# A change to a kernel

A Trainium2 kernel in raw Bass. Each change is traced through the code before it is run; then its result is given, and at the end why.

## The inputs

From the reference program:

~~~python
kernel_name = 'mk_sandwich_d1_jaxref_r4_9d0476'
~~~

The reference program's inputs, by name, type and shape:

~~~text
L0_attn_x: float32 [4, 1024, 256]
L0_attn_W_dq: float32 [64, 256]
L0_attn_W_uq: float32 [256, 64]
L0_attn_W_dkv: float32 [64, 256]
L0_attn_W_uk: float32 [256, 64]
L0_attn_W_uv: float32 [256, 64]
L0_attn_W_o: float32 [256, 256]
L0_ffn_Wg: float32 [256, 8]
L0_ffn_gamma: float32 [8, 256]
L0_ffn_beta: float32 [8, 256]
L0_ffn_W1: float32 [8, 256, 1024]
L0_ffn_b1: float32 [8, 1024]
L0_ffn_W2: float32 [8, 1024, 256]
L0_ffn_b2: float32 [8, 256]
~~~

## The kernel

This version passes the check below. Parts that the changes do not touch are left out, as marked.

~~~python
from contextlib import ExitStack
import numpy as np
import concourse.bass as bass
from concourse import mybir
F32 = mybir.dt.float32
F32R = mybir.dt.float32r
BF16 = mybir.dt.bfloat16
ALU = mybir.AluOpType
ACT = mybir.ActivationFunctionType
AX = mybir.AxisListType
P = 128
B, T, C = 4, 1024, 256
N = B * T
NH, HS, KVL = 16, 16, 64
CT = C // P
CH = 512
NCH = T // CH
TC = CH // P
TB = T // P
GH = 4
NG = NH // GH
KR = 3 * HS
KM = KR + 2
VW = HS + 1
LN_EPS = 1e-5
SCRATCH = "Internal"
def settle(eng, passed):
    eng.sem_inc(passed, 1)
class Store:
    def __init__(self, nc, ctx, tag):
        self.nc, self.ctx, self.tag = nc, ctx, tag
    def sb(self, name, shape, dt=F32):
        return self.ctx.enter_context(self.nc.sbuf_tensor(f"{self.tag}_{name}", shape, dt))
    def ps(self, name, shape, dt=F32):
        return self.ctx.enter_context(self.nc.psum_tensor(f"{self.tag}_{name}", shape, dt))
    def sem(self, name):
        return self.ctx.enter_context(self.nc.semaphore(f"{self.tag}_{name}"))
NSL = NG
E, F = 8, 1024
HALF_W = C * F // P
# ... lines 41 to 54 stand in the diff
    loaded, qg, kg = slots["loaded"][slot], slots["q"][slot], slots["k"][slot]
    qs, ks = (d[n][bass.ds(b + g // NG, 1)].rearrange("o k c t -> (o k) c t") for n in ("qs", "ks"))
    for h in range(GH):
# ... lines 58 to 64 stand in the diff
    sp.dma_start(slots["v"][slot][:], d["vs"][bass.ds(b * NG + g, 1)].rearrange("o p k w -> (o p) k w")
                 ).then_inc(loaded, 16)
def project(nc, d, keep, slots):
    with ExitStack() as ctx:
        s = Store(nc, ctx, "proj")
        ident = keep["ident"]
        wz = s.sb("wz", [P, CT, P])
        wdq = s.sb("wdq", [KVL, C])
        wuqT = s.sb("wuqT", [P, C])
        wuq = s.sb("wuq", [P, CT, KVL])
        wuk = s.sb("wuk", [P, CT, KVL])
        wuv = s.sb("wuv", [P, CT, KVL])
        woT = s.sb("woT", [P, CT, C])
        amat = s.sb("amat", [KVL, KVL])
        kvw = s.sb("kvw", [P, 2, C])
        x = s.sb("x", [P, 2, TC, C])
# ... lines 81 to 91 left out
        rows01 = s.sb("rows01", [2, 2, 2 * T], F32R)
# ... lines 93 to 96 left out
        w_in = s.sem("w_in")
        x_in = [s.sem(f"x_in{u}") for u in range(2)]
        a_made, a_kept, kv_made, kv_kept = (s.sem(n) for n in ("a_made", "a_kept", "kv_made", "kv_kept"))
        stats_done, mv_done, veps_done, rstd_done, xn_done = (
            s.sem(n) for n in ("stats_done", "mv_done", "veps_done", "rstd_done", "xn_done"))
        consts = s.sem("consts")
        xT_made, xT_kept, z_made, z_kept = (s.sem(n) for n in ("xT_made", "xT_kept", "z_made", "z_kept"))
        qk_made, hi_done, lo_done = (s.sem(n) for n in ("qk_made", "hi_done", "lo_done"))
        v_made, v_kept = s.sem("v_made"), s.sem("v_kept")
        rows_made, rows_stored = s.sem("rows_made"), s.sem("rows_stored")
        stored = [s.sem(f"stored{u}") for u in range(2)]
        PER = 16 * (4 + NG)
        NC = B * NCH
        def exists(c):
            return not isinstance(c, int) or c < NC
        with nc.Block() as block:
            @block.sync
            def _(sp):
                for dst, src in ((ident[:], d["ident"]),
                                 (wuq[:], d["wuq"].rearrange("(k p) m -> p k m", p=P)),
                                 (wuk[:], d["wuk"].rearrange("(k p) m -> p k m", p=P)),
                                 (wuv[:], d["wuv"].rearrange("(k p) m -> p k m", p=P)),
# ... lines 119 to 125 stand in the diff
                for k in range(2):
                    sp.dma_start(d["rows01"][k].rearrange("p h t -> p (h t)"), rows01[:, k].bitcast(F32)
                                 ).then_inc(rows_stored, 16)
                def store(b):
                    for u in range(2):
                        c = b * 2 + u
                        cols = slice(u * CH, (u + 1) * CH)
                        for m, name in ((0, "qs"), (2, "ks")):
                            dst = d[name][bass.ds(b, 1)].rearrange("o k (m p) t -> (o k) p m t", p=P)
# ... lines 135 to 139 left out
                        for g in range(NG):
                            vs = d["vs"][bass.ds(b * NG + g, 1)].rearrange("o p k w -> (o p) k w")
                            sp.dma_start(vs[:, u * TC:(u + 1) * TC, :],
                                         v[:, u, :, g * GH:(g + 1) * GH, :].rearrange("p k h w -> p k (h w)")
                                         ).then_inc(stored[u], 16)
                with sp.Fori(0, B - 1) as b:
                    store(b)
# ... lines 147 to 152 stand in the diff
                for u in range(2):
                    sp.wait_ge(stored[u], PER * B + 1)
            @block.gpsimd
            def _(pool):
                def load(c, u):
                    pool.dma_start(x[:, u], d["x"][bass.ds(c * CH, CH), :].rearrange("(k p) c -> p k c", p=P)
                                   ).then_inc(x_in[u], 16)
                def deviation(c, u):
                    pool.wait_ge(mv_done, c * TC + TC)
                    settle(pool, keep["passed"])
                    pool.tensor_scalar(veps[:, u], mv[:, u, :, 1], LN_EPS, None, ALU.add).then_inc(veps_done, 1)
                    pool.wait_ge(veps_done, c + 1)
                    pool.tensor_tensor(rstd[:, u], veps[:, u], mhalf[:], ALU.pow).then_inc(rstd_done, 1)
# ... lines 166 to 172 stand in the diff
                pool.memset(rows01[:, 0].bitcast(F32), 0.0).then_inc(rows_made, 1)
                pool.memset(rows01[:, 1].bitcast(F32), 1.0).then_inc(rows_made, 1)
                with pool.Fori(0, B - 1) as b:
# ... lines 176 to 181 left out
            def _(dve):
                def moments(c, u, n):
                    dve.wait_ge(x_in[u], n * 16)
                    settle(dve, keep["passed"])
                    for t in range(TC):
                        dve.bn_stats(stats[:, u, t], x[:, u, t]).then_inc(stats_done, 1)
                    dve.wait_ge(stats_done, c * TC + TC)
                    settle(dve, keep["passed"])
                    for t in range(TC):
                        dve.bn_aggr(mv[:, u, t], stats[:, u, t]).then_inc(mv_done, 1)
                def normalise(c, u):
                    dve.wait_ge(rstd_done, c + 1)
                    if not (isinstance(c, int) and c < 2):
                        dve.wait_ge(xT_made, c - 1)
                    for t in range(TC):
# ... lines 197 to 202 stand in the diff
                normalise(0, 0)
                dve.wait_ge(a_made, 1)
                dve.tensor_copy(amat[:], psZ[0:KVL, 0:KVL]).then_inc(a_kept, 1)
                normalise(1, 1)
                dve.wait_ge(kv_made, 1)
                dve.tensor_copy(kvw[KVL:P], psQ[KVL:P, 0:2, 0:C]).then_inc(kv_kept, 1)
# ... lines 209 to 223 left out
            def _(act):
                act.nop().then_inc(z_kept, 1)
                act.nop().then_inc(v_kept, 2)
                for u in range(2):
                    act.nop().then_inc(stored[u], 1)
# ... lines 229 to 235 stand in the diff
                        c = b * 2 + u
                        act.wait_ge(z_made, c + 1)
                        act.activation(z[:, u], psZ[:], ACT.Copy).then_inc(z_kept, 1)
# ... lines 239 to 241 left out
                        for m in range(4):
                            act.wait_ge(qk_made, c * 4 + m + 1)
                            act.activation(hi[:, u, m], psQ[:, m], ACT.Copy).then_inc(hi_done, 1)
                            if m % 2 == 1:
                                act.wait_ge(v_made, c * 2 + m // 2 + 1)
                                for t in range(m - 1, m + 1):
                                    act.activation(v[:, u, t, :, 0:HS], psV[:, t % 2].rearrange("p (h w) -> p h w", h=NH),
# ... lines 249 to 253 left out
            def _(pe):
                def turn(c, u):
                    pe.wait_ge(xn_done, c + 1)
                    if not (isinstance(c, int) and c == 0):
                        pe.wait_ge(xT_kept, c)
                    for t in range(TC):
                        for k in range(CT):
# ... lines 261 to 267 stand in the diff
                for k in range(CT):
                    pe.matmul(psQ[KVL:P, 1, 0:C], wuv[:, k], woT[:, k], start=(k == 0), stop=(k == CT - 1))
                pe.wait_ge(a_kept, 1)
                pe.matmul(psQ[KVL:P, 0, 0:C], amat[:], wdq[:], start=True, stop=True).then_inc(kv_made, 1)
                turn(0, 0)
                pe.wait_ge(kv_kept, 1)
                def body(b):
                    for u in range(2):
# ... lines 276 to 278 left out
                        for k in range(CT):
                            ins = pe.matmul(psZ[:], wz[:, k], xnT[:, u, k], start=(k == 0), stop=(k == CT - 1))
                        ins.then_inc(z_made, 1)
                        if exists(c + 1):
                            turn(c + 1, 1 - u)
# ... lines 284 to 296 left out
BLOCKS = [(c, j) for c in range(NCH) for j in range((c + 1) * TC)]
STEPS = [(c, j, p) for c, j in BLOCKS for p in range(2)]
NB, NS = len(BLOCKS), len(STEPS)
NPT = 4
DIAG = [n for n, (c, j) in enumerate(BLOCKS) if j >= c * TC]
def max_units():
# ... lines 303 to 309 left out
    for i in range(2, TB):
        for h in range(GH):
            add((h,), ((i, 0, min(CH, (i + 1) * P), i),))
        if i == 5:
            for e in range(2):
                add((e, e + 2), ((i, CH, 2 * P, 4 + i),))
        if i > 5:
            for h in range(GH):
                add((h,), ((i, CH, (i - 3) * P, 4 + i),))
    return out
UNITS = max_units()
NU = len(UNITS)
HALF = NU // 4 * 2
NBK = 3
# ... lines 324 to 342 stand in the diff
assert JOBS % NBK == 0 and NB % NPT == 0
# ... lines 344 to 350 stand in the diff
        qg, kg, vg, loaded = slots["q"], slots["k"], slots["v"], slots["loaded"]
        pt = s.sb("pt", [P, NPT, GH, CH])
        pm = s.sb("pm", [P, 2, TB + TC, GH])
        nh = s.sb("nh", [P, GH, 2, TB], F32R)
        mt = s.sb("mt", [GH * 2 * TB, P], F32R)
        ot = s.sb("ot", [P, CH])
        sums = s.sb("sums", [P, 2, TC, GH, VW])
        rec = s.sb("rec", [P, 2, TC, GH])
        minus = s.sb("minus", [P, TC, GH])
        onesb = s.sb("onesb", [1, CH], BF16)
        zeros = s.sb("zeros", [P, C])
        raw = s.sb("raw", [P, HALF_W])
        raw_hi = s.sb("raw_hi", [P, HALF_W], F32R)
        blank_rows = NT * XT // (B * NG)
        assert blank_rows % P == 0
        ps_s = [s.ps(f"ps_s{i}", [P, 2, CH]) for i in range(2)]
# ... lines 367 to 373 stand in the diff
        bank_read = [s.sem(f"bank_read{i}") for i in range(NBK)]
        raw_in, split_hi, split_lo, split_out = (s.sem(n) for n in ("raw_in", "split_hi", "split_lo", "split_out"))
        pm_done, nh_hi, nh_done = (s.sem(n) for n in ("pm_done", "nh_hi", "nh_done"))
        def at(b, g, per, more):
            return b * (NG * per) + (g * per + more)
        def ahead(b, g, n):
            return not isinstance(b, int) or b * NG + g + n < B * NG
        first = [("unit", 0, m) for m in range(NU)] + [("unit", 1, m) for m in range(HALF)]
        first[NU + 6:NU + 6] = [("turn", 0, 0), ("turn", 0, 1)]
        def numbered(b):
            out, n = [], len(first)
            for g in range(NG):
                steps = []
                for k in range(NS):
                    here = [j for j in AFTER[k] if ahead(b, g, j[1])]
                    steps.append([(j, n + i) for i, j in enumerate(here)])
                    n += len(here)
                out.append(steps)
            return out, n
        def turns(b, n):
            return b * (JOBS * NG // NBK) + n // NBK
        with nc.Block() as block:
            @block.sync
            def _(sp):
                def max_rows(g, b, n):
                    sp.wait_ge(bank_read[n % NBK], turns(b, n) + 1)
                    slot = g % NSL
                    for h in range(GH):
                        r = 64 * (h % 2) + KR
                        sp.dma_start(qg[slot][r:r + 2, h // 2, :].bitcast(F32).rearrange("k (t q) -> k t q", q=P),
                                     mt[h * 2 * TB:(h + 1) * 2 * TB, :].bitcast(F32)).then_inc(m_in[slot], 16)
# ... lines 405 to 410 stand in the diff
                def fetch_raw(expert, which):
                    if which == 0:
                        sp.dma_start(raw[:].rearrange("p (k f) -> p k f", k=CT),
                                     d["w1"][bass.ds(expert, 1)].rearrange("o (k p) f -> (o p) k f", p=P)).then_inc(raw_in, 16)
                    else:
                        sp.dma_start(raw[:].rearrange("p (k c) -> p k c", c=C),
                                     d["w2"][bass.ds(expert, 1)].rearrange("o (k p) c -> (o p) k c", p=P)).then_inc(raw_in, 16)
                def keep_split(b, g):
                    sp.wait_ge(split_lo, at(b, g, 2, 2))
                    halves = d["ws"][bass.ds(b * (NG // 2) + g // 2, 1), g % 2]
# ... lines 421 to 426 left out
                max_rows(0, 0, first.index(("turn", 0, 0)))
                sp.wait_ge(started, 2)
                def body(b):
                    for g, steps in enumerate(numbered(b)[0]):
                        if ahead(b, g, 3):
                            sp.wait_ge(pv_done, at(b, g, NB, NPT))
                            load_group(sp, d, slots, b, g + 3)
                        if ahead(b, g, 1):
                            max_rows(g + 1, b, turn_job(steps))
                        keep_split(b, g)
# ... lines 437 to 456 stand in the diff
                    pool.wait_ge(y_done, at(b, g, 2, c + 1))
                    half = 1 - c
                    dst = y[:, b * NG + g + c, half * TC:(half + 1) * TC, :].rearrange("p t (h w) -> p t h w", h=GH)
                    got = sums[:, c]
                    pool.tensor_tensor(rec[:, c], got[:, :, :, HS], minus[:], ALU.pow).then_inc(rec_done, 1)
                    pool.wait_ge(rec_done, at(b, g, 2, c + 1))
                    pool.tensor_tensor(dst, got[:, :, :, 0:HS], rec[:, c].unsqueeze(3).to_broadcast([P, TC, GH, HS]),
                                       ALU.mult).then_inc(y_done, 1)
                def clear(b, g, blk):
                    c, j = BLOCKS[blk]
                    off = (j - c * TC) * P
                    square = pt[:, blk % NPT, :, off:off + P]
                    pool.wait_ge(ex_done, at(b, g, NS, 2 * blk + 2 + 2))
                    pool.affine_select(square, square, [[0, GH], [1, P]], ALU.is_ge, 0.0, base=0,
                                       channel_multiplier=-1).then_inc(masked, 1)
                def split(b, g):
                    pool.wait_ge(raw_in, at(b, g, 16, 16))
                    for n in range(2):
                        part = slice(n * HALF_W // 2, (n + 1) * HALF_W // 2)
                        pool.tensor_copy(raw_hi[:, part], raw[:, part]).then_inc(split_hi, 1)
                    for n in range(2):
                        part = slice(n * HALF_W // 2, (n + 1) * HALF_W // 2)
# ... lines 479 to 481 left out
                for b in range(B):
                    steps, after = numbered(b)
                    for g in range(NG):
                        for k, step in enumerate(steps[g]):
                            if k == TB:
                                split(b, g)
                            for what, n in step:
# ... lines 489 to 494 left out
            def _(pe):
                pe.nop().then_inc(pv_done, NPT)
                pe.wait_ge(started, 1)
                pe.matmul(ps_o[:], onesb[:, 0:P], onesb[:], start=True, stop=True)
# ... lines 499 to 531 stand in the diff
                    pe.wait_ge(nh_done, at(b, g, 1, 1))
                    settle(pe, keep["passed"])
                    return pe.transpose(out[0:GH * 2 * TB, 0:P], nh[:].rearrange("p h k t -> p (h k t)").bitcast(F32), ident[:])
                def turn_out(b, g, c, out):
                    pe.wait_ge(ot_done, at(b, g, 2, c + 1))
                    for t in range(TC):
                        ins = pe.transpose(out[:, t * P:(t + 1) * P], ot[:, t * P:(t + 1) * P], ident[:])
# ... lines 539 to 550 stand in the diff
                    slot, out = g % NSL, ps_s[k % 2]
                    if k == 0:
                        pe.wait_ge(m_in[slot], at(b, g // NSL * NSL, 16, 64))
# ... lines 554 to 562 stand in the diff
                    slot = g % NSL
                    if blk in DIAG:
                        pe.wait_ge(masked, at(b, g, len(DIAG), DIAG.index(blk) + 1))
                    else:
                        pe.wait_ge(ex_done, at(b, g, NS, 2 * blk + 2 + 2))
                    if j == 0:
                        pe.wait_ge(ot_done, at(b, g, 2, 1 + c))
                    off = max(0, (j - c * TC) * P)
                    for h in range(GH):
                        ins = pe.matmul(ps_o[32 * h:32 * h + VW, off:CH], vg[slot][:, j, h * VW:(h + 1) * VW],
                                        pt[:, blk % NPT, h, off:CH], start=(j == 0), stop=(j == (c + 1) * TC - 1))
                    ins.then_inc(pv_done, 1)
                jobs(0, 0, [(what, n) for n, what in enumerate(first)])
                def body(b):
                    for g, steps in enumerate(numbered(b)[0]):
                        for k in range(NS):
# ... lines 579 to 593 left out
            def _(act):
                act.nop().then_inc(ex_done, 2)
                act.nop().then_inc(y_done, 2)
                def fill_mt(b, g, half, n, at_b):
                    act.wait_ge(bank_made[n % NBK], turns(at_b, n) + 1)
                    if half == 1:
                        act.nop().then_inc(bank_read[n % NBK], 1)
                        return
                    if not (isinstance(b, int) and b * NG + g == 0):
                        act.wait_ge(m_in[(g - 1) % NSL], at(b, (g - 1) // NSL * NSL, 16, 64))
                    act.activation(mt[:], ps_m[n % NBK][0:GH * 2 * TB, 0:P], ACT.Copy).then_inc(bank_read[n % NBK], 1)
                def keep_out(b, g, c):
                    act.wait_ge(pv_done, at(b, g, NB, NPT + TC * c))
                    act.activation(ot[:], ps_o[:], ACT.Copy).then_inc(ot_done, 1)
                def keep_sums(b, g, c, n):
                    act.wait_ge(bank_made[n % NBK], turns(b, n) + 1)
                    act.wait_ge(y_done, at(b, g, 2, c + 1))
                    got = ps_m[n % NBK][:].rearrange("p (t h w) -> p t h w", t=TC, h=GH)
                    act.activation(sums[:, c], got[:, :, :, 0:VW], ACT.Copy).then_inc(bank_read[n % NBK], 1)
# ... lines 613 to 615 left out
                def body(b):
                    for g, steps in enumerate(numbered(b)[0]):
                        for k, (c, j, p) in enumerate(STEPS):
                            blk = k // 2
                            act.wait_ge(st_made, at(b, g, NS, k + 1))
                            act.wait_ge(pv_done, at(b, g, NB, blk + 1))
                            off = max(0, (j - c * TC) * P)
                            act.activation(pt[:, blk % NPT, 2 * p:2 * p + 2, off:CH], ps_s[k % 2][:, :, off:CH],
                                           ACT.Exp, scale=HS ** -0.5).then_inc(ex_done, 1)
# ... lines 625 to 639 left out
            def _(dve):
                def unit(b, g, m, src):
                    heads, pieces = UNITS[m]
                    _, _, keys, place = pieces[0]
                    h, src = heads[0], src[:, 0:unit_keys(m)]
                    if len(pieces) > 1:
                        return dve.tensor_reduce(pm[:, g % 2, 0:TB + 1:TB, h:h + 3:2],
                                                 src.rearrange("p (s h k) -> p s h k", h=2, k=keys), AX.X, ALU.max)
                    if len(heads) > 1:
                        return dve.tensor_reduce(pm[:, g % 2, place, h:h + 3:2],
                                                 src.rearrange("p (h k) -> p h k", k=keys), AX.X, ALU.max)
                    return dve.tensor_reduce(pm[:, g % 2, place, h:h + 1], src, AX.X, ALU.max)
                def negate(b, g, n, at_b, stage):
                    q = pm[:, g % 2]
                    if stage == 0:
                        for i in range(n - NBK, n):
                            dve.wait_ge(bank_read[i % NBK], turns(at_b, i) + 1)
                        dve.tensor_tensor(q[:, TC:TB], q[:, TC:TB], q[:, TB:TB + TC], ALU.max).then_inc(pm_done, 1)
# ... lines 658 to 666 left out
                def job(b, g, what, n):
                    kind, more, m = what
# ... lines 669 to 671 left out
                    dve.wait_ge(bank_made[bank], turns(b, n) + 1)
                    unit(b, g + more, m, ps_m[bank]).then_inc(bank_read[bank], 1)
# ... lines 674 to 688 left out
K = 2
# ... lines 690 to 694 left out
TILES = N // P
def route(nc, d, keep):
    with ExitStack() as ctx:
        s = Store(nc, ctx, "route")
        ident = keep["ident"]
        y, xf = keep["y"], keep["xf"]
        wgt, slot, base = keep["wgt"], keep["slot"], keep["base"]
# ... lines 702 to 715 left out
        before = s.sb("before", [P, P], BF16)
# ... lines 717 to 724 left out
        which = s.sb("which", [P, K, TB])
        pick = s.sb("pick", [P, K, TB, E])
        taken = s.sb("taken", [P, TB, E], BF16)
        part = s.sb("part", [P, E])
# ... lines 729 to 734 left out
        zeros = s.sb("zeros", [P, C])
# ... lines 736 to 745 left out
        de = s.sb("de", [P, TILES])
# ... lines 747 to 753 left out
        ps_g = s.ps("ps_g", [P, TB, E])
        ps_r = s.ps("ps_r", [P, TB, E])
        ps_n = s.ps("ps_n", [P, E])
# ... lines 757 to 762 stand in the diff
        turned, turn_kept, gated, ranked, weights_in, slots_in, gb_made = (
            s.sem(n) for n in ("turned", "turn_kept", "gated", "ranked", "weights_in", "slots_in", "gb_made"))
        exp_done, scattered, picked, owned, xf_kept, root_done = (
            s.sem(n) for n in ("exp_done", "scattered", "picked", "owned", "xf_kept", "root_done"))
        counting, counted, pad_known, padded, rows_known = (
            s.sem(n) for n in ("counting", "counted", "pad_known", "padded", "rows_known"))
        def tile(buf, b, t):
            return buf[:, bass.ds(b * TB + t, 1), :].rearrange("p o c -> p (o c)")
        def head_tile(b, t):
            return y[:, bass.ds(b * NG + 1, NG), t, :]
        def by_group(buf, t):
            return buf[:, t].rearrange("p (g w) -> p g w", g=NG)
        with nc.Block() as block:
            @block.sync
            def _(sp):
                for dst, src in ((wg[:], d["wg"].rearrange("(k p) e -> p k e", p=P)), (before[:], d["before"]),
# ... lines 779 to 784 stand in the diff
                for e in range(E):
                    row = sp.value_load(pad[0:1, e:e + 1], min_val=e * CAP, max_val=e * CAP + N)
                    sp.dma_start(d["xs"][bass.ds(row, XT), :].rearrange("(k p) c -> p k c", p=P),
                                 zeros[:].unsqueeze(1).to_broadcast([P, XT // P, C])).then_inc(padded, 16)
                sp.wait_ge(padded, 16 * E)
            @block.gpsimd
            def _(pool):
                pool.memset(mhalf[:], -0.5).then_inc(consts, 1)
                pool.memset(ones[:], 1.0).then_inc(consts, 1)
                pool.memset(ones_sq[:], 1.0).then_inc(consts, 1)
                pool.memset(zeros[:], 0.0).then_inc(consts, 1)
                for which, w in enumerate((w1, w2)):
                    for part in range(2):
                        pool.dma_start(w[part][:].bitcast(F32).rearrange("p k f -> p (k f)"), d["ws"][0, which, part]
                                       ).then_inc(keep["w_in0"], 16)
                pool.wait_ge(consts, 4)
# ... lines 801 to 827 left out
                pool.wait_ge(scattered, 16 * K * TILES)
            @block.vector
            def _(dve):
                dve.wait_ge(consts, 3)
                def moments(n, src, call):
                    settle(dve, keep["passed"])
                    for t in range(TB):
                        dve.bn_stats(stats[:, n, t], src(t)).then_inc(stat, 1)
                    dve.wait_ge(stat, call * TB + TB)
                    settle(dve, keep["passed"])
# ... lines 838 to 843 stand in the diff
                                          by_group(yn, t), ALU.add).then_inc(x1_done, 1)
                    dve.wait_ge(x1_done, b * TB + TB)
                def normalise(b, call):
# ... lines 847 to 853 left out
                def pick_experts(b):
                    n = 0
                    def then(ins):
                        nonlocal n
                        n += 1
                        ins.then_inc(step, 1)
                        dve.wait_ge(step, b * STEPS_B + (n + START))
# ... lines 861 to 883 left out
                    dve.tensor_copy(slot[:, :, bass.ds(b * TB, TB)], slot_f[:]).then_inc(slots_in, 1)
# ... lines 885 to 905 left out
                dve.memset(total[:], 0.0).then_inc(step, 1)
                dve.tensor_scalar(efirst[:], ei[:], float(CAP), None, ALU.mult).then_inc(step, 1)
                dve.wait_ge(step, START)
# ... lines 909 to 915 left out
                def then(ins):
                    nonlocal n
                    n += 1
                    ins.then_inc(step, 1)
                    dve.wait_ge(step, n)
# ... lines 921 to 961 left out
            def _(act):
# ... lines 963 to 970 left out
                def keep_batch(b, call):
# ... lines 972 to 982 left out
                    act.activation(xf[:, bass.ds(b * TB, TB), :], xb[:], ACT.Copy).then_inc(xf_kept, 1)
# ... lines 984 to 992 left out
            def _(pe):
# ... lines 994 to 1025 left out
def experts(nc, d, keep):
    with ExitStack() as ctx:
        s = Store(nc, ctx, "moe")
        ident, base, gb = keep["ident"], keep["base"], keep["gb"]
# ... lines 1030 to 1033 left out
        rows = s.sb("rows", [P, 2, C])
# ... lines 1035 to 1043 left out
        w_in, w_used = [keep["w_in0"], s.sem("w_in1")], s.sem("w_used")
        b_in = [s.sem(f"b_in{r}") for r in range(2)]
        rows_in, turned, xg_done, xh_done, xl_done, h_made, hf_done, hh_done, hl_done, up_done, out_made, o_done, stored = (
            s.sem(n) for n in ("rows_in", "turned", "xg_done", "xh_done", "xl_done", "h_made", "hf_done", "hh_done", "hl_done",
                               "up_done", "out_made", "o_done", "stored"))
        b_used = s.sem("b_used")
        pieces = ((0, 0), (0, 1), (1, 0))
# ... lines 1051 to 1060 left out
        with nc.Block() as block:
            @block.sync
            def _(sp):
# ... lines 1064 to 1066 left out
                def fetch(slots):
                    sp.dma_start(rows[:], slots).then_inc(rows_in, 16)
# ... lines 1069 to 1073 left out
                def tile(r, i):
                    ahead = tile_slots(i + 2)
                    sp.wait_ge(turned, i + 2)
                    fetch(ahead)
                    sp.wait_ge(o_done, i * 2 + 4)
                    sp.dma_start(d["ys"][bass.ds(i * XT, XT), :].rearrange("(k p) c -> p k c", p=P), o[:]
                                 ).then_inc(stored, 16)
# ... lines 1081 to 1087 left out
            def _(pool):
# ... lines 1089 to 1108 left out
            def _(pe):
                pe.nop().then_inc(w_used, 2)
                pe.nop().then_inc(up_done, 1)
                def turn(n):
# ... lines 1113 to 1119 left out
                def tile(r, i):
                    pe.wait_ge(xl_done, i + 1)
                    for f in range(FT):
                        pe.wait_ge(hf_done, i * FT + (f + 1))
                        n = 0
                        for k in range(CT):
                            for a, m in pieces:
                                ins = pe.matmul(ps_h[f % NHB][:], w1[r][a][:, k, f * P:(f + 1) * P], xT[m][:, k],
                                                start=(n == 0), stop=(n == 3 * CT - 1))
                                n += 1
                        ins.then_inc(h_made, 1)
                    turn(i + 2)
                    pe.wait_ge(o_done, i * 2 + 2)
                    for f in range(FT):
                        pe.wait_ge(hl_done, i * FT + (f + 1 + NHB))
                        for t in range(XT // P):
                            for a, m in pieces:
                                ins = pe.matmul(ps_o[t][:], hT[a][:, f, t * P:(t + 1) * P], w2[r][m][:, f],
                                                start=(f == 0 and (a, m) == pieces[0]),
                                                stop=(f == FT - 1 and (a, m) == pieces[-1]))
                    ins.then_inc(out_made, 1)
# ... lines 1141 to 1143 left out
                def leave(last):
                    pe.wait_ge(out_made, last)
# ... lines 1146 to 1148 left out
            def _(act):
# ... lines 1150 to 1159 left out
                def tile(r, i):
                    for f in range(FT):
                        act.wait_ge(h_made, i * FT + (f + 1))
                        act.wait_ge(hl_done, i * FT + (f + 1))
                        act.activation(hf[:, f % NHB], ps_h[f % NHB][:], ACT.Relu, bias=b1[r][:, f:f + 1]).then_inc(hf_done, 1)
                    feed(bass.ds(i + 1, 1), i + 2)
# ... lines 1166 to 1170 left out
            def _(dve):
# ... lines 1172 to 1178 left out
                def tile(r, i):
                    for f in range(FT):
                        dve.wait_ge(hf_done, i * FT + (f + 1 + NHB))
                        dve.tensor_copy(hT[0][:, f], hf[:, f % NHB]).then_inc(hh_done, 1)
                        dve.wait_ge(hh_done, i * FT + (f + 1))
                        dve.tensor_tensor(hT[1][:, f], hf[:, f % NHB], hT[0][:, f], ALU.subtract).then_inc(hl_done, 1)
                    feed(i + 2)
                    dve.wait_ge(out_made, i + 1)
                    dve.wait_ge(stored, i * 16 + 1)
                    for t in range(XT // P):
                        dve.tensor_tensor(o[:, t], ps_o[t][:], b2[r][:], ALU.add).then_inc(o_done, 1)
                def leave(last):
                    dve.wait_ge(o_done, last * 2 + 2)
# ... lines 1192 to 1196 left out
def combine(nc, d, keep):
    with ExitStack() as ctx:
        s = Store(nc, ctx, "comb")
        y, xf, wgt, slot = keep["y"], keep["xf"], keep["wgt"], keep["out_slot"]
# ... lines 1201 to 1213 left out
        gathered = [s.sem(f"gathered{q}") for q in range(NQ)]
        consts, w0, w1, w2, st, ag, ve, rt, rs, zd, done, stored = (
            s.sem(n) for n in ("consts", "w0", "w1", "w2", "st", "ag", "ve", "rt", "rs", "zd", "done", "stored"))
        def part(q):
            return range(ENDS[q], ENDS[q + 1])
        with nc.Block() as block:
            @block.gpsimd
            def _(pool):
                pool.memset(mhalf[:], -0.5).then_inc(consts, 1)
                pool.wait_ge(consts, 1)
# ... lines 1224 to 1242 left out
            def _(act):
                for t in range(TILES):
                    act.activation(acc[:, t], xf[:, t], ACT.Identity, scale=wgt[:, 2, t:t + 1]).then_inc(w0, 1)
# ... lines 1246 to 1251 left out
            def _(dve):
                def attention(q):
                    for t in part(q):
# ... lines 1255 to 1257 left out
                        dve.tensor_tensor(z, z, y[:, b * NG + 1:(b + 1) * NG + 1, t % TB, :], ALU.add).then_inc(done, 1)
                for q in range(NQ):
# ... lines 1260 to 1268 left out
                    for t in part(q):
                        dve.wait_ge(w2, t + 1)
                        dve.bn_stats(stats[:, t], acc[:, t]).then_inc(st, 1)
                    for t in part(q):
# ... lines 1273 to 1279 left out
            def _(sp):
                for q in range(NQ):
                    sp.wait_ge(done, ENDS[q + 1])
# ... lines 1283 to 1302 stand in the diff
        keep["base"] = s.sb("base", [P, E + 1], mybir.dt.int32)
        keep["tile_row"] = s.sb("tile_row", [1, NT + 2], mybir.dt.int32)
        keep["gb"] = s.sb("gb", [P, 2, CT, NT + 2])
        with ExitStack() as inner:
            w = Store(nc, inner, "weights")
            keep["w_in0"] = w.sem("in0")
            keep["w1_0"] = [w.sb(f"w1_0{p}", [P, CT, F], F32R) for p in "hl"]
            keep["w2_0"] = [w.sb(f"w2_0{p}", [P, FT, C], F32R) for p in "hl"]
            route(nc, d, keep)
            experts(nc, d, keep)
        combine(nc, d, keep)
def kernel(**inputs):
    import concourse.bacc as bacc
# ... lines 1316 to 1337 stand in the diff
        "etile": (np.arange(E, dtype=np.float32) * (CAP // XT)).reshape(E, 1),
        "gamma": w["gamma"], "beta": w["beta"], "w1": w["W1"], "w2": w["W2"],
        "b1": w["b1"].reshape(E, FT, P).transpose(2, 0, 1), "b2": w["b2"],
# ... lines 1341 to 1343 left out
    for name in _INS:
        arrays[name] = np.ascontiguousarray(arrays[name])
        d[name] = nc.dram_tensor(f"in_{name}", arrays[name].shape, mybir.dt.from_np(arrays[name].dtype),
                                 kind="ExternalInput").ap()
    d["qs"] = nc.dram_tensor("qs", (B, 2, NH * HS, T), F32, kind=SCRATCH).ap()
    d["ks"] = nc.dram_tensor("ks", (B, 2, NH * HS, T), F32, kind=SCRATCH).ap()
    d["vs"] = nc.dram_tensor("vs", (B * NG, P, TB, GH * VW), F32, kind=SCRATCH).ap()
    d["ws"] = nc.dram_tensor("ws", (E, 2, 2, P, HALF_W), F32, kind=SCRATCH).ap()
    d["rows01"] = nc.dram_tensor("rows01", (2, 2, 2, T), F32, kind=SCRATCH).ap()
    d["xs"] = nc.dram_tensor("xs", (E * CAP, C), F32, kind=SCRATCH).ap()
# ... lines 1354 to 1358 left out
~~~

## The check

Each version is built for the chip and then run in the instruction-level simulator with its race detector on. The run must end, and the outputs must be finite and agree with the reference within bounds. A version can fail by a data race, a semaphore race, a deadlock, NaN or inf, wrong values, a read of memory that it has not written, or a refusal by the build. The simulator fills memory that was never written with NaN and refuses most reads of bytes that still belong to an earlier tile.

## Change 1, to the kernel above

~~~diff
--- before.py
+++ after.py
@@ -41,14 +41,15 @@
 assert B * NG == 2 * E
 def add_slot(slots, s, g):
     slots["q"].append(s.sb(f"q{g}", [P, 2, T], F32R))
-    slots["k"].append(s.sb(f"k{g}", [P, 2, T], F32R))
+    slots["k"].append(s.sb(f"k{g}", [P, GH, T], F32R))
     slots["v"].append(s.sb(f"v{g}", [P, TB, GH * VW]))
     slots["loaded"].append(s.sem(f"loaded{g}"))
+    slots["init"].append(s.sem(f"init{g}"))
 LOADS = 16 * (4 * GH + 3) // NSL
 ONES = 16 * 2
 def load_ones(sp, d, slots, slot):
     for e in range(2):
-        sp.dma_start(slots["k"][slot][64 * e + KR:64 * e + KM].bitcast(F32), d["rows01"][1]
+        sp.dma_start(slots["k"][slot][64 * e + KR:64 * e + KM, e::2, :].bitcast(F32), d["rows01"][1]
                      ).then_inc(slots["loaded"][slot], 16)
 def load_group(sp, d, slots, b, g):
     slot = g % NSL
@@ -58,7 +59,7 @@
         head = g % NG * GH + h
         r, c = 64 * (h % 2), slice(head * HS, (head + 1) * HS)
         for dst, src in ((qg[r:r + HS, h // 2, :], qs[0, c]), (qg[r + HS:r + KR, h // 2, :], qs[:, c]),
-                         (kg[r:r + 2 * HS, h // 2, :], ks[:, c]), (kg[r + 2 * HS:r + KR, h // 2, :], ks[0, c])):
+                         (kg[r:r + 2 * HS, h, :], ks[:, c]), (kg[r + 2 * HS:r + KR, h, :], ks[0, c])):
             sp.dma_start(dst.bitcast(F32), src).then_inc(loaded, 16)
     for e in range(2):
         sp.dma_start(qg[64 * e + KR:64 * e + KM].bitcast(F32), d["rows01"][0]).then_inc(loaded, 16)
@@ -119,7 +120,7 @@
                                  (woT[:], d["woT"].rearrange("(k p) m -> p k m", p=P)),
                                  (wdq[:], d["wdq"]),
                                  (wz[:], d["wz"].rearrange("(k p) m -> p k m", p=P)),
-                                 (wuqT[0:KVL], d["wuqT"]), (keep["pick"][:], d["pick"]),
+                                 (wuqT[0:KVL], d["wuqT"]), (keep["identb"][:], d["identb"]),
                                  (keep["future"][:], d["future"])):
                     sp.dma_start(dst, src).then_inc(w_in, 16)
                 sp.wait_ge(rows_made, 2)
@@ -147,6 +148,7 @@
                 sp.wait_ge(rows_stored, 32)
                 for u in range(2):
                     sp.wait_ge(stored[u], PER + 1)
+                sp.wait_ge(slots["init"][0], 1)
                 load_ones(sp, d, slots, 0)
                 load_group(sp, d, slots, 0, 0)
                 store(B - 1)
@@ -166,7 +168,8 @@
                 load(0, 0)
                 load(1, 1)
                 for n, (dst, value) in enumerate(((mhalf[:], -0.5), (kvw[0:KVL], 0.0), (wuqT[KVL:P], 0.0),
-                                                  (v[:, :, :, :, HS:VW], 1.0))):
+                                                  (v[:, :, :, :, HS:VW], 1.0),
+                                                  (slots["q"][0][:].bitcast(F32), 0.0))):
                     pool.memset(dst, value).then_inc(consts, 1)
                     pool.wait_ge(consts, n + 1)
                 deviation(0, 0)
@@ -197,6 +200,7 @@
                         ins = dve.tensor_scalar(xn[:, u, t], x[:, u, t], mv[:, u, t, 0:1], rstd[:, u, t:t + 1],
                                                 ALU.subtract, ALU.mult)
                     ins.then_inc(xn_done, 1)
+                dve.memset(slots["k"][0][:].bitcast(F32), 0.0).then_inc(slots["init"][0], 1)
                 dve.nop().then_inc(lo_done, 4)
                 moments(0, 0, 1)
                 moments(1, 1, 1)
@@ -229,7 +233,7 @@
                 def keep_xT(c, u):
                     act.wait_ge(xT_made, c + 1)
                     act.activation(xnT[:, u], psX[:], ACT.Copy).then_inc(xT_kept, 1)
-                act.wait_ge(consts, 4)
+                act.wait_ge(consts, 5)
                 keep_xT(0, 0)
                 def body(b):
                     for u in range(2):
@@ -261,7 +265,7 @@
                             ins = pe.transpose(psX[:, k, t * P:(t + 1) * P], xn[:, u, t, k * P:(k + 1) * P], ident[:])
                     ins.then_inc(xT_made, 1)
                 pe.wait_ge(w_in, 16 * 10)
-                pe.wait_ge(consts, 4)
+                pe.wait_ge(consts, 5)
                 for k in range(CT):
                     ins = pe.matmul(psZ[0:KVL, 0:KVL], wuq[:, k], wuk[:, k], start=(k == 0), stop=(k == CT - 1))
                 ins.then_inc(a_made, 1)
@@ -324,19 +328,28 @@
 def unit_keys(m):
     heads, pieces = UNITS[m]
     return len(heads) * sum(keys for _, _, keys, _ in pieces)
+MATMUL, VALUES, SWITCH, MASK = 0.235 / CH, 0.44 / CH, 0.2, 0.125
+def past(k):
+    c, j, _ = STEPS[k]
+    return max(0, (j - c * TC) * P)
 def bank_jobs():
-    work = [("unit", 1, m) for m in range(HALF, NU, 2)] + [("unit", 2, m) for m in range(0, HALF, 2)]
-    cost = [2 * unit_keys(m) + 128 for _, _, m in work]
-    width = [CH - max(0, (j - c * TC) * P) + 96 for c, j, _ in STEPS]
+    work = [("unit", 1, m) for m in range(HALF, NU)] + [("unit", 2, m) for m in range(HALF)]
+    cost = [unit_keys(m) * MATMUL + len(UNITS[m][0]) * MASK * any(k0 + keys == (i + 1) * P for i, k0, keys, _ in UNITS[m][1])
+            for _, _, m in work]
+    taken = [2 * (CH - past(k)) * MATMUL for k in range(NS)]
+    for k in range(1, NS, 4):
+        taken[k] += SWITCH + sum((CH - past(2 * (blk % NB))) * VALUES for blk in (k // 2 - 2, k // 2 - 1))
+    even = (sum(taken) + sum(cost)) / NS
+    room = [max(0, even - t) for t in taken]
     out, step, done = [[] for _ in STEPS], 0, 0
-    for (kind, more, m), c in zip(work, cost):
-        while step < NS - 1 and (done + c / 2) / sum(cost) > sum(width[:step + 1]) / sum(width):
+    for job, c in zip(work, cost):
+        while step < NS - 1 and (done + c / 2) / sum(cost) > sum(room[:step + 1]) / sum(room):
             step += 1
-        out[step] += [(kind, more, m), (kind, more, m + 1)]
+        out[step].append(job)
         done += c
     out[5] += [("out", 0, 0)]
     out[13] += [("out", 0, 1)]
-    out[17] += [("turn", 1, 0), ("turn", 1, 1)]
+    out[16] += [("turn", 1, 0), ("turn", 1, 1)]
     return out
 AFTER = bank_jobs()
 JOBS = sum(len(x) for x in AFTER)
@@ -344,7 +357,7 @@
 def attend(nc, d, keep, slots):
     with ExitStack() as ctx:
         s = Store(nc, ctx, "att")
-        ident, pick, future = keep["ident"], keep["pick"], keep["future"]
+        ident, identb, future = keep["ident"], keep["identb"], keep["future"]
         y = keep["y"]
         for g in range(1, NSL):
             add_slot(slots, s, g)
@@ -367,7 +380,7 @@
         ps_m = [s.ps(f"ps_m{i}", [P, CH]) for i in range(NBK)]
         ps_o = s.ps("ps_o", [P, CH])
         m_in = [s.sem(f"m_in{g}") for g in range(NSL)]
-        started, masked, xf_in, blank = s.sem("started"), s.sem("masked"), s.sem("xf_in"), s.sem("blank")
+        started, masked, blank = s.sem("started"), s.sem("masked"), s.sem("blank")
         st_made, ex_done, pv_done, ot_done, rec_done, y_done = (
             s.sem(n) for n in ("st_made", "ex_done", "pv_done", "ot_done", "rec_done", "y_done"))
         bank_made = [s.sem(f"bank_made{i}") for i in range(NBK)]
@@ -405,6 +418,7 @@
                 def turn_job(steps):
                     return next(n for step in steps for what, n in step if what == ("turn", 1, 0))
                 for g in range(1, NSL):
+                    sp.wait_ge(slots["init"][g], 2)
                     load_ones(sp, d, slots, g)
                     if g < 3:
                         load_group(sp, d, slots, 0, g)
@@ -437,20 +451,18 @@
                         sp.dma_start(d["ys"][bass.ds(b * (NG * blank_rows) + g * blank_rows, blank_rows), :]
                                      .rearrange("(p k) c -> p k c", p=P),
                                      zeros[:].unsqueeze(1).to_broadcast([P, blank_rows // P, C])).then_inc(blank, 16)
-                        if g == 1:
-                            sp.dma_start(keep["xf"][:, bass.ds(b * TB, TB)],
-                                         d["x"][bass.ds(b * T, T), :].rearrange("(k p) c -> p k c", p=P)
-                                         ).then_inc(xf_in, 16)
                 with sp.Fori(0, B - 1) as b:
                     body(b)
                 body(B - 1)
-                sp.wait_ge(xf_in, 16 * B)
                 sp.wait_ge(blank, 16 * B * NG)
             @block.gpsimd
             def _(pool):
                 pool.memset(onesb[:], 1.0).then_inc(started, 1)
                 pool.memset(zeros[:], 0.0).then_inc(started, 1)
                 pool.memset(minus[:], -1.0).then_inc(started, 1)
+                for g in range(1, NSL):
+                    pool.memset(qg[g][:].bitcast(F32), 0.0).then_inc(slots["init"][g], 1)
+                    pool.memset(kg[g][:].bitcast(F32), 0.0).then_inc(slots["init"][g], 1)
                 pool.wait_ge(started, 3)
                 def divide(b, g, c, n):
                     pool.wait_ge(bank_read[n % NBK], turns(b, n) + 1)
@@ -499,33 +511,21 @@
                 def free(b, n):
                     if not (isinstance(b, int) and n < NBK):
                         pe.wait_ge(bank_read[n % NBK], turns(b, n))
-                def units(b, g, m, n):
-                    pieces = UNITS[m][1]
+                def unit(b, g, m, out):
+                    heads, pieces = UNITS[m]
                     slot = g % NSL
                     if m == 0:
                         pe.wait_ge(loaded[slot], at(b, g // NSL * NSL, LOADS, NSL * LOADS + ONES))
-                    at_col, last = 0, [None, None]
+                    end = 0
                     for i, k0, keys, _ in pieces:
-                        for pair in range(len(UNITS[m][0])):
+                        for h in heads:
                             diag = k0 + keys == (i + 1) * P
-                            end = at_col + keys
-                            for e in range(2):
-                                h = UNITS[m + e][0][pair]
-                                rows = slice(64 * e, 64 * e + KM)
-                                if at_col == 0:
-                                    free(b, n + e)
-                                last[e] = pe.matmul(ps_m[(n + e) % NBK][:, at_col:end], qg[slot][rows, h // 2, i * P:(i + 1) * P],
-                                                    kg[slot][rows, h // 2, k0:k0 + keys], start=True, stop=not diag)
+                            ins = pe.matmul(out[:, end:end + keys], qg[slot][:, h // 2, i * P:(i + 1) * P],
+                                            kg[slot][:, h, k0:k0 + keys], start=True, stop=not diag)
+                            end += keys
                             if diag:
-                                for z in range(2):
-                                    for e in range(2):
-                                        rows = slice(64 * e, 64 * e + 64)
-                                        col = end - P + z * (P // 2)
-                                        last[e] = pe.matmul(ps_m[(n + e) % NBK][:, col:col + P // 2], pick[rows, z], future[rows, z],
-                                                            start=False, stop=z == 1)
-                            at_col = end
-                    for e in range(2):
-                        last[e].then_inc(bank_made[(n + e) % NBK], 1)
+                                ins = pe.matmul(out[:, end - P:end], identb[:], future[:], start=False, stop=True)
+                    return ins
                 def max_turn(b, g, half, out):
                     if half == 1:
                         return pe.nop()
@@ -539,12 +539,8 @@
                     return ins
                 def jobs(b, g, todo):
                     for (kind, more, m), n in todo:
-                        if kind == "unit":
-                            if m % 2 == 0:
-                                units(b, g + more, m, n)
-                            continue
                         free(b, n)
-                        do = {"turn": max_turn, "out": turn_out}[kind]
+                        do = {"unit": unit, "turn": max_turn, "out": turn_out}[kind]
                         do(b, g + more, m, ps_m[n % NBK]).then_inc(bank_made[n % NBK], 1)
                 def scores(b, g, k):
                     c, j, p = STEPS[k]
@@ -554,9 +550,8 @@
                     pe.wait_ge(ex_done, at(b, g, NS, k + 1))
                     off = max(0, (j - c * TC) * P)
                     for e in range(2):
-                        rows = slice(64 * e, 64 * e + KM)
-                        ins = pe.matmul(out[:, e, off:CH], kg[slot][rows, p, j * P:(j + 1) * P],
-                                        qg[slot][rows, p, c * CH + off:(c + 1) * CH], start=True, stop=True)
+                        ins = pe.matmul(out[:, e, off:CH], kg[slot][:, 2 * p + e, j * P:(j + 1) * P],
+                                        qg[slot][:, p, c * CH + off:(c + 1) * CH], start=True, stop=True)
                     ins.then_inc(st_made, 1)
                 def values(b, g, blk):
                     c, j = BLOCKS[blk]
@@ -757,6 +752,7 @@
         ps_t = s.ps("ps_t", [1, NT + 2])
         ps_b = s.ps("ps_b", [P, 2, CT, NT + 2])
         c_in, consts = s.sem("c_in"), s.sem("consts")
+        xf_in = s.sem("xf_in")
         stat, aggr, rs, step = s.sem("stat"), s.sem("aggr"), s.sem("rs"), s.sem("step")
         ve_done, yn_done, x1_done, xf_done, xh_done = (
             s.sem(n) for n in ("ve_done", "yn_done", "x1_done", "xf_done", "xh_done"))
@@ -779,6 +775,9 @@
                                  (ei[:], d["ei"]), (ti[:], d["ti"]), (gam[:, 0], d["gamma"]), (gam[:, 1], d["beta"]),
                                  (etile[:], d["etile"])):
                     sp.dma_start(dst, src).then_inc(c_in, 16)
+                for b in range(B):
+                    sp.dma_start(xf[:, b * TB:(b + 1) * TB], d["x"][b * T:(b + 1) * T, :].rearrange("(k p) c -> p k c", p=P)
+                                 ).then_inc(xf_in, 16)
                 sp.wait_ge(consts, 4)
                 sp.wait_ge(pad_known, 1)
                 settle(sp, keep["passed"])
@@ -838,6 +837,8 @@
                     for t in range(TB):
                         dve.bn_aggr(mv[:, n, t], stats[:, n, t]).then_inc(aggr, 1)
                 def residual(b):
+                    if not isinstance(b, int) or b < B:
+                        dve.wait_ge(xf_in, b * 16 + 16)
                     for t in range(TB):
                         dve.wait_ge(yn_done, b * TB + t + 1)
                         dve.tensor_tensor(head_tile(b, t), tile(xf, b, t).rearrange("p (g w) -> p g w", g=NG),
@@ -1283,20 +1284,20 @@
                     sp.dma_start(d["out"][ENDS[q] * P:ENDS[q + 1] * P, :].rearrange("(k p) c -> p k c", p=P),
                                  zn[:, ENDS[q]:ENDS[q + 1]]).then_inc(stored, 16)
                 sp.wait_ge(stored, 16 * NQ)
-_INS = ["x", "wz", "wdq", "wuqT", "wuq", "wuk", "wuv", "woT", "ident", "pick", "future",
+_INS = ["x", "wz", "wdq", "wuqT", "wuq", "wuk", "wuv", "woT", "ident", "identb", "future",
         "wg", "before", "ei", "ti", "etile", "gamma", "beta", "w1", "w2", "b1", "b2"]
 def build(nc, d):
     with ExitStack() as ctx:
         s = Store(nc, ctx, "keep")
         keep = {"ident": s.sb("ident", [P, P]), "passed": s.sem("passed"),
-                "pick": s.sb("pick", [P, 2, P], BF16), "future": s.sb("future", [P, 2, P // 2], BF16)}
+                "identb": s.sb("identb", [P, P], BF16), "future": s.sb("future", [P, P], BF16)}
         keep["y"] = s.sb("y", [P, B * NG + 1, TB, GH * HS])
-        keep["xf"] = s.sb("xf", [P, TILES, C])
         with ExitStack() as inner:
-            slots = {part: [] for part in ("q", "k", "v", "loaded")}
+            slots = {part: [] for part in ("q", "k", "v", "loaded", "init")}
             add_slot(slots, Store(nc, inner, "slots"), 0)
             project(nc, d, keep, slots)
             attend(nc, d, keep, slots)
+        keep["xf"] = s.sb("xf", [P, TILES, C])
         keep["wgt"] = s.sb("wgt", [P, 3, TILES])
         keep["slot"] = s.sb("slot", [P, K, TILES], mybir.dt.uint32)
         keep["out_slot"] = s.sb("out_slot", [P, K, TILES], mybir.dt.uint32)
@@ -1316,22 +1317,13 @@
     import ml_dtypes
     from concourse.bass_utils import run_bass_kernel_spmd
     w = {k.replace("L0_attn_", "").replace("L0_ffn_", ""): np.asarray(a) for k, a in inputs.items()}
-    half = P // 2
-    pick = np.zeros((half, 2, P), np.float32)
-    future = np.zeros((half, 2, half), np.float32)
-    pick[:, 0, :half] = np.eye(half)
-    future[:, 0] = np.triu(np.full((half, half), -1e30), 1)
-    pick[:half - 1, 1, half:P - 1] = np.eye(half - 1)
-    pick[half - 1, 1, :half] = 1.0
-    future[:, 1] = future[:, 0]
-    future[half - 1, 1] = -1e30
+    future = np.triu(np.full((P, P), -1e30, np.float32), 1)
     arrays = {
         "x": w["x"].reshape(N, C),
         "wz": np.concatenate([w["W_dq"].T, w["W_dkv"].T], axis=1),
         "wdq": w["W_dq"], "wuqT": w["W_uq"].T, "wuq": w["W_uq"], "wuk": w["W_uk"], "wuv": w["W_uv"], "woT": w["W_o"].T,
         "ident": np.eye(P, dtype=np.float32),
-        "pick": np.tile(pick, (2, 1, 1)).astype(ml_dtypes.bfloat16),
-        "future": np.tile(future, (2, 1, 1)).astype(ml_dtypes.bfloat16),
+        "identb": np.eye(P).astype(ml_dtypes.bfloat16), "future": future.astype(ml_dtypes.bfloat16),
         "wg": w["Wg"], "before": np.triu(np.ones((P, P)), 1).astype(ml_dtypes.bfloat16),
         "ei": np.tile(np.arange(E, dtype=np.float32), (P, 1)),
         "ti": np.tile(np.arange(NT + 2, dtype=np.float32), (E, 1)),
~~~

### Trace

1. Hunks in order.
- `add_slot`: k grows from [P,2,T] to [P,GH,T]; new semaphore `init{g}`.
- `load_ones`, `load_group`: k rows are addressed by head.
- project: `pick` becomes `identb`; sp waits `init[0]`; pool memsets q0 (fifth `consts`); dve memsets k0; act and pe wait `consts` 5.
- `bank_jobs`: single units, new costs, turn at step 16 instead of 17.
- attend: `xf_in` and its DMA leave; pool memsets q and k of slots 1..3; sp waits `init[g]` 2.
- pe: `unit` replaces `units`; scores use all 128 rows.
- route: four DMAs fill `xf` on a new `xf_in`; `residual` waits on it.
- build, kernel: `xf` is allocated after attend; `identb` and `future` are [P,P] bf16.

2. Space. Each k slot goes from 2·1024·4 = 8192 bytes to 16384. Four slots add 32768 bytes in attend. The removed `xf` is 32·256·4 = 32768 bytes. `pick` took 512 bytes and `identb` takes 256, while `future` stays at 256. Attend therefore ends 256 bytes smaller; project has one larger slot but no `xf`. In route the slots are gone and `xf` returns at its old size. No growth.

3. Does every row that the full-height matmul reads have data? For slot 0, `pool.memset` covers q0 and `dve.memset` covers k0. For g = 1..3 pool clears both before `wait_ge(started, 3)`. Head h=1 writes k rows 64..111 at index 1; ones go to rows 112..113 at `e::2`, heads 1 and 3. Rows 0..63 of k[:,1] stay zero, so they multiply head 0's finite q rows by zero. Head 0 mirrors this. Rows 50..63 and 114..127 are zero in both operands. The `load_ones` destination is [2,2,T], matching `rows01[1]`.

4. Are those memsets ordered before the DMAs? Slots 1..3: sp waits `init[g]` 2, and exactly two pool instructions add one each. Slot 0 k: sp waits `init[0]` 1 from dve. Slot 0 q has no direct wait, but act passes `wait_ge(consts, 5)` before its `body`, and the stores counted in `stored[u] >= PER + 1` follow act's products. That chain orders q0's memset. The pool memsets depend on nothing, so sp cannot hang on them.

5. Mask and PSUM. In `unit`, output rows are queries and columns keys. `identb.T @ future` adds -1e30 where column > row, on the last P columns, `start=False` after the piece's own start. A later piece's start clears bits of the bank, but the earlier piece is already finished and its data remain. Widths stay at most 512 fp32. Operands begin at partition 0 with 128 rows. `scores` picks k index 2p+e and q index p, agreeing with `h // 2` and `h` in the loader.

6. Job count and placement. The visible loop plus the divisibility assertion fit NU = 38, HALF = 18, JOBS = 42, though lines 303 to 309 are left out. The work list has 20 + 18 = 38 entries, as many unit jobs as before, so bank turns per group stay 14. Costs: units 18..37 sum to about 5.97, units 0..17 to about 6.0. Taken time sums to about 13.6 and even is about 1.07. Room: k0 0.60, k1 0.07, k2 and k3 0.71, k4 0.83, k5 0; cumulative about 4.8 at k7, 5.5 at k9, 7.3 at k12, 13.2 at k23. Half of the work is reached by about k12.

7. Could `turn` at 16 come before a unit of g+1? No: those units end near k12, and job numbers follow the list. sp's `max_rows` waits for `bank_read` of the turn, so the q rows it overwrites have been read by all units of that group. `load_group` for g+3 waits at the same `pv_done` as before, and units of g+2 find their slot loaded early. The dve placement of negate is left out; it takes its number from the same tables.

8. `jobs` now calls `free(b, n)` before every job and increments `bank_made` once per job. The old form did one increment per member of the pair. Totals agree.

9. `xf` lifetime. It now reuses slot bytes after attend's block, whose DMAs are waited through `blank` and consumers. In route the first writer is the sp DMA, and the printed first reader is `residual`, which waits. So presence of a wait is not the problem; its count needs tracing.

10. `for b in range(B): sp.dma_start(xf[:, b * TB:...]).then_inc(xf_in, 16)` issues four DMAs back to back, with no wait between them, all on `xf_in`. The total is 64. `residual(0)` waits `b * 16 + 16` = 16, then reads tiles 0..7. `residual(1)` waits 32, `residual(3)` 64. Can 16 be reached without all of DMA 0? Each DMA's destination has 128 partitions, so up to 16 engines each post one. If fifteen engines finish DMA 0 and one of those also finishes its share of DMA 1, the sum is 16 while the last engine's partitions are stale. The Trainium skill's DMA page describes exactly this for two in-flight DMAs on one semaphore, and says completion is not FIFO per issuing engine.

11. Does anything else order them? `yn_done` comes from normalisation of y and says nothing about `xf_in`. The sp queue gives issue order only. Only the wait at b = 3 covers the full count. The removed attend code waited `xf_in` only at `16 * B`, a full total. Other visible streams keep overlapping transfers apart: `x_in[u]`, `stored[u]`; counts such as `raw_in` are serialised through their buffer. The intermediate waits at 16, 32 and 48 can thus be met by different increments.

12. Remaining places. `w_in` still counts ten DMAs for 160. `_INS` and the `identb` dtype agree with the bf16 tile. The guard `b < B` skips a wait only past the last batch.

13. Weighing. Padding, ordering of memsets, masks, job order and space close. The open fault is the shared `xf_in` with partial waits over four unordered DMAs. The forecast is a semaphore race at `residual`'s first wait; the associated stale read of `xf` would be its consequence. The residual doubt is whether the checker treats DMAs of one queue as completing in order, which the skill denies for the chip.

Verdict before the run: it fails with a semaphore race (chance of passing: 39 in 100).

### Result

The version failed with a semaphore race.

~~~text
SemaphoreRace: DVE (I-6736) waits for semaphore $164 route_xf_in >= 16, which can be met by SP (I-6273) (incremented it to 16) and also by SP (I-6276) (incremented it to 64): on hardware the wait may pass after either.
~~~

## Trying a fix

Steps 10 and 11 found this fault. In the message, DVE's I-6736 is the wait of `residual` for 16; I-6273, which reached 16, fits the first `xf` DMA and I-6276, which reached 64, the fourth. The full total, `16 * B`, is the only count that no subset can meet.

~~~diff
--- before.py
+++ after.py
@@ -839,5 +839,5 @@
                 def residual(b):
                     if not isinstance(b, int) or b < B:
-                        dve.wait_ge(xf_in, b * 16 + 16)
+                        dve.wait_ge(xf_in, 16 * B)
                     for t in range(TB):
                         dve.wait_ge(yn_done, b * TB + t + 1)
~~~

Four DMAs add 16 each, so 64 needs every increment and no later one exists to stand in. `b` may be symbolic, and a constant total needs no semaphore chosen by batch. The DMAs precede sp's waits on `consts` and `pad_known`, so DVE's earlier wait for 64 should not close a cycle. Space and semaphore counts stay. The remaining risk is a second fault in the later part of route or a reader of `xf` in left-out lines. Chance of passing: 84 in 100.

The patched version passed the check.

The pass confirms that a wait for all 64 closes the reported race and that no second fault showed; the patched version was not run on a chip. The patch cures the fault but adds more order than batch 0 needs: `residual(0)` reads tiles 0 to 7 only, yet now waits for all four loads, so its overlap with the later three is given up. The four loads may still overlap one another.

## Why change 1 failed

The deciding rule is on the DMA page of the Trainium skill: a DMA's 16 comes from up to 16 engines that finish independently, so a partial count over loads in flight together names no load. A run on a chip could read stale rows of `xf` too, since the page records stale partitions from this pattern. Before the change the loads were issued in attend, whose visible wait, `sp.wait_ge(xf_in, 16 * B)`, took the full total.

The trace in hindsight. Step 10 decided it; its sum of fifteen engines plus one early increment is right. Step 11 is false where it lists `stored[u]` among streams that "keep overlapping transfers apart": `PER = 16 * (4 + NG)` is 128, so eight DMAs of a batch share each `stored[u]`. Its printed waits take whole batches, `PER + 1` and `PER * B + 1`, and what keeps one batch's stores from overlapping the next is in left-out lines. Its words on `raw_in` rest on left-out lines. Step 6 takes NU = 38 with lines of `max_units` left out, and step 7 leaves the placement of `negate` unseen. The first result settles the doubt in step 13: the checker does not take DMAs of one queue as completing in order.

To carry over. When a change issues several DMAs in a row on one semaphore, check every wait below the total: it is safe only if every increment that it does not count is ordered after the wait, or after the increments that it counts, for example because the later DMA is issued only once that count has landed. Otherwise wait for the full total, or give each load in flight its own semaphore.
